# A change to a kernel

A Trainium2 kernel in raw Bass. Each change is traced through the code before it is run; then its result is given, and at the end why.

## The kernel

This version passes the check below. Parts that the changes do not touch are left out, as marked.

~~~python
from contextlib import ExitStack
import concourse.bass as bass
from concourse import mybir
F32 = mybir.dt.float32
F32R = mybir.dt.float32r
I32 = mybir.dt.int32
I16 = mybir.dt.int16
U16 = mybir.dt.uint16
U32 = mybir.dt.uint32
BF16 = mybir.dt.bfloat16
ALU = mybir.AluOpType
ACT = mybir.ActivationFunctionType
AX = mybir.AxisListType
ds = bass.ds
P = 128
NODES = 625
TILES = 5
FULL = TILES - 1
# ... lines 19 to 25 left out
DIM = 768
KD = DIM // P
WCOL = 384
# ... lines 29 to 37 left out
BACKS = 3
# ... lines 39 to 47 left out
EXPERTS = 8
# ... lines 49 to 56 left out
LOW_ROW = 32
CHOSEN = 2
MORE = NODES * CHOSEN // (SLOT_ROWS + 1)
XSLOTS = EXPERTS + MORE
CHOICES = TILES * CHOSEN
RING = 4
RAWS = 4
GHEADS, GCOL = 4, 256
# ... lines 65 to 76 left out
        self.slot = first % 2
# ... lines 78 to 80 left out
        self.eng, self.sem, self.before, self.n = eng, sem, 0, 0
# ... lines 82 to 87 left out
        self.start, self.per = self.before + self.n, per
        self.before, self.n = self.start + per * i, 0
    def leave(self, times):
        assert self.n == self.per, (self.n, self.per)
        self.before, self.n = self.start + self.per * times, 0
def build(nc, a, out):
    with ExitStack() as ctx:
        def dram(name, shape, dt):
            return nc.dram_tensor(name, shape, dt, kind="Internal").ap()
        def f32(ap):
            return ap.bitcast(F32)
        def sem(name):
            return ctx.enter_context(nc.semaphore(name))
        def sems(name, n):
            return [sem(f"{name}{k}") for k in range(n)]
# ... lines 103 to 127 left out
        W = [keep2(f"weight{s}", [P, UNIT]) for s in range(2)]
# ... lines 129 to 140 left out
        ps = ctx.enter_context(nc.psum_tensor("banks", [P, 8, BANK], F32))
        graph = ExitStack()
        gr, _ = allocator(graph)
# ... lines 144 to 157 left out
        with ExitStack() as here:
            srt, _ = allocator(here)
# ... lines 160 to 202 left out
        with ExitStack() as here:
            one, _ = allocator(here)
# ... lines 205 to 212 left out
        with ExitStack() as here:
            aj, _ = allocator(here)
# ... lines 215 to 217 left out
        with ExitStack() as here:
            ag, _ = allocator(here)
# ... lines 220 to 227 left out
        with ExitStack() as here:
            ma, _ = allocator(here)
# ... lines 230 to 263 left out
        with ExitStack() as here:
# ... lines 265 to 301 left out
            place = fe("place", [P, CHOICES], I32)
# ... lines 303 to 323 left out
            y_rows = bias_row
            mixer_in = fe("mixer_in", [P, 2, DIM], F32)
            in_gain, in_shift = [mixer_in[:, k, :] for k in range(2)]
        raw_ready = sems("raw_ready", 2)
# ... lines 328 to 362 left out
        part_out = sems("part_out", STAGES)
        part_in = sems("part_in", BACKS)
# ... lines 365 to 377 left out
        cleared = sem("cleared")
        chosen_ready = sem("chosen_ready")
        rank_full = sem("rank_full")
        placed = sem("placed")
        sent = sem("sent")
        slot_ready = [sems(f"slot_ready{n}_", 2) for n in range(2)]
        t_full = sems("t_full", 2)
        t_hi = sems("t_hi", 2)
        t_lo = sems("t_lo", 2)
        eraw_ready = [sems(f"eraw_ready{n}_", RAWS) for n in range(2)]
        e_hi = sems("e_hi", 2)
        e_lo = sems("e_lo", 2)
        e_used = sems("e_used", 2)
        h_full = sems("h_full", 2)
        h_act = sems("h_act", 2)
        y_full = sems("y_full", 2)
        y_used = sems("y_used", 2)
        y_out = [sems(f"y_out{n}_", 2) for n in range(2)]
        back = sems("back", TILES)
# ... lines 397 to 404 left out
        gat_in = sems("gat_in", 2)
        late_in = sems("late_in", 2)
# ... lines 407 to 431 left out
        LAYERS = [[(KD, P, HID0), (HC0, HP0, HID0B), (HB0, P, DIM)], [(KD, P, HID1), (HC1, P, DIM)]]
        PART = [[KD, HC0, HB0], [2, 3]]
        FULL_BANKS = [[[0], [1], [2, 3]], [[0, 1, 2], [3, 4]]]
# ... lines 435 to 439 left out
        def turns(n):
            return range(1 - len(LAYERS[n]), XSLOTS)
        def visits(n, turn):
            return [(l, v) for l in range(len(LAYERS[n])) for v in [turn + len(LAYERS[n]) - 1 - l] if 0 <= v < XSLOTS]
        def parts(n, l):
            return LAYERS[n][l][0] // PART[n][l]
        UNITS = [[(l, v, j) for turn in turns(n) for l, v in visits(n, turn) for j in range(parts(n, l))] for n in range(2)]
        SPLITS = [len(u) for u in UNITS]
        def unit_size(n, u):
            l = UNITS[n][u][0]
            return LAYERS[n][l][1], PART[n][l], LAYERS[n][l][2]
        def t_chunks(n, l):
            k_of, per = LAYERS[n][l][0], -(-LAYERS[n][l][0] // len(T_BANKS[n][l]))
            return [range(k, min(k + per, k_of)) for k in range(0, k_of, per)]
        def t_target(n, l, v, ks):
            if l == 0:
                return at(XT, slice(None), slice(ks[0], ks[-1] + 1), slice(v % 2 * P, (v % 2 + 1) * P))
            return at(hT, slice(0, LAYERS[n][l][1]), slice(H_AT[n][l] + ks[0], H_AT[n][l] + ks[-1] + 1))
        def t_source(n, l, bank, ks):
            return ps[0:LAYERS[n][l][1], bank, 0:len(ks) * P].rearrange("p (k n) -> p k n", k=len(ks))
        def full_cols(n, l):
            width = LAYERS[n][l][2] // len(FULL_BANKS[n][l])
            return [(bank, slice(c * width, (c + 1) * width), width) for c, bank in enumerate(FULL_BANKS[n][l])]
        def h_cols(n, l, cols):
            return slice(BIAS_AT[n][l] + cols.start, BIAS_AT[n][l] + cols.stop)
        def slot_at(base, v):
            return base[v * SLOT_ROWS:(v + 1) * SLOT_ROWS, :]
        RAW4, W4 = raw + raw_more, W + W_more
# ... lines 468 to 479 left out
        ROW_DONE = [max(i for i, (_, t) in enumerate(ROW_ORDER) if t == tile) + 1 for tile in range(TILES)]
        TR_BANKS = {TR_MIX_IN: [0, 1] * TILES, TR_MIX_OUT: [4, 5] * FULL + [5, 6]}
        TR_BANK = {start + i: bank for start, banks in TR_BANKS.items() for i, bank in enumerate(banks)}
# ... lines 483 to 485 left out
        GAT = [(GHEADS, 1, KD), (1, DIM // GCOL, GAT1 // P)]
# ... lines 487 to 493 left out
        places = [[held[0]] + back_pairs, held]
# ... lines 495 to 500 left out
        def mm3(pe, dst, s, m, start, stop, after=None):
# ... lines 502 to 506 left out
        def at(pair, *idx):
            return pair[0][idx], pair[1][idx]
        def kv_block(s, m):
            return slice((2 * s + m) * P, (2 * s + m + 1) * P)
        def kv_own(t):
            return t[:, :].rearrange("p (s x) -> p s x", s=2)[:, :, 0:2 * P].rearrange("p s (m y) -> p s m y", m=2)[:, :, :, 0:HEAD0]
        def kv_parts(bank):
            return [ps[:, bank, 0:4 * P].rearrange("p (s m h d) -> p s m h d", s=2, m=2, h=2)[:, :, :, h, :] for h in range(2)]
        def value_cols(col, t, h):
            return attnV[:, :, 3 * col:3 * col + 3, t * P + h * HEAD0:t * P + (h + 1) * HEAD0]
        def by_head(row):
            return row.rearrange("p (k s d) -> p s k d", k=3, s=2)
        def unit_view(slot, k, n, rows=P):
            return [w[0:rows, 0:k * n].rearrange("p (k n) -> p k n", k=k) for w in W4[slot]]
        def chunks(w):
            return w.rearrange("(k p) o -> p k o", p=P)
        def words(counts):
            return counts.rearrange("p g c -> p (g c)").bitcast(U32)
        def end_phase(eng, me, n):
            eng.drain().then_inc(ends[me], 1)
            for e in ends:
                if e != me:
                    eng.wait_ge(ends[e], n)
# ... lines 530 to 546 left out
        def _(sp):
            def load(u, src):
                if not (isinstance(u.n, int) and u.n < 2):
                    sp.wait_ge(unit_ready, u.n - 1)
                rows, k, n = src.shape
                dst = raw[u.slot][0:rows, 0:k * n].rearrange("p (k n) -> p k n", k=k)
                sp.dma_start(dst, src).then_inc(raw_ready[u.slot], 16)
            def store():
                for t in range(FULL):
                    sp.wait_ge(rows_done, t + 1)
                    sp.dma_start(out[t * P:(t + 1) * P, :], X[:, t, :]).then_inc(stored, 16)
                sp.wait_ge(rows_done, TILES)
                for rows in EVEN_ROWS:
                    sp.dma_start(out[FULL * P + rows.start:FULL * P + rows.stop, :], X[rows, FULL, :]).then_inc(stored, 16)
                sp.wait_ge(stored, 16 * (FULL + len(EVEN_ROWS)))
            x = a["x"]
            sp.dma_start(X[:, 0:FULL, :], x[0:FULL * P, :].rearrange("(t p) d -> p t d", p=P)).then_inc(x_in, 16)
            sp.wait_ge(pad_zero, 1)
            for rows in EVEN_ROWS:
                sp.dma_start(X[rows, FULL, :], x[FULL * P + rows.start:FULL * P + rows.stop, :]).then_inc(x_in, 16)
            for t, n in ((src_i, "src"), (dst_i, "dst"), (typ_i, "edge_type_8")):
                sp.dma_start(t[:, :], a[n].rearrange("(p c) -> p c", p=EDGE_ROWS)).then_inc(edges_in, 16)
# ... lines 569 to 574 left out
            sp.wait_ge(scattered, 16 * EDGE_COLS)
            sp.dma_start(sorted_sb[:, :], sorted_dram.rearrange("(p c) o -> p (c o)", p=P)).then_inc(sorted_in, 16)
# ... lines 577 to 584 left out
            def back_load(h):
                sp.dma_start(back_rows[h % BACKS][:, :, :].rearrange("p t n -> p (t n)"), product_dram[h]).then_inc(part_in[h % BACKS], 16)
            for h in range(2):
                relation_load(0, h)
            for h in range(HALVES):
                if h + 2 < HALVES:
                    relation_load(0, h + 2)
                if h == HALVES - 1:
                    for k in range(STAGES):
                        sp.wait_ge(part_out[k], 16 * len(range(k, TILES, STAGES)))
                    back_load(0)
                for t in range(TILES):
                    n = h * TILES + t
                    sp.wait_ge(part_hi, n + 1)
                    sp.dma_start(product_dram[h, :, t * WCOL:(t + 1) * WCOL], stage[n % STAGES]).then_inc(part_out[n % STAGES], 16)
            pair_load(U_ROOT2, "L0_gnn_root2")
            for k in range(STAGES):
                sp.wait_ge(part_out[k], 16 * (CHUNKS // STAGES))
            sp.wait_ge(part_full, CHUNKS)
            for h in range(1, HALVES):
                if h >= BACKS:
                    sp.wait_ge(agg_full, TILES * (h - BACKS + 1))
                back_load(h)
            for h in range(HALVES):
                relation_load(1, h)
            sp.wait_ge(c_added, RELS - 1)
            sp.dma_start(count_dram, adj[:, 0:TILES, :].rearrange("p t c -> p (t c)")).then_inc(c_out, 16)
            def expert_loads(n, weights):
                placed_seen = False
                for u, (l, v, j) in enumerate(UNITS[n]):
                    rows, k, cols = unit_size(n, u)
                    s = u % RAWS
                    if v >= EXPERTS and not placed_seen:
                        sp.wait_ge(placed, 2 * (n + 1))
                        placed_seen = True
                    expert = v if v < EXPERTS else sp.value_load(slot_expert[0:1, v:v + 1], min_val=0, max_val=EXPERTS - 1)
                    sp.wait_ge(e_lo[n], u + 1)
                    sp.dma_start(RAW4[s][0:rows, 0:k * cols].rearrange("p (k n) -> p k n", k=k),
                                 weights[l][ds(expert, 1), :, j * k:(j + 1) * k, :].rearrange("e p k o -> (e p) k o")).then_inc(eraw_ready[n][s], 16)
            w1 = a["L0_ffn_W1"].rearrange("e (k p) o -> e p k o", p=P)
            w2 = a["L0_ffn_W2"].rearrange("e (k p) o -> e p k o", p=HP0)
            w3 = a["L0_ffn_W3"].rearrange("e (k p) o -> e p k o", p=P)
            expert_loads(0, [w1, w2, w3])
            sp.wait_ge(e_lo[0], RAWS + SPLITS[0])
            with sp.Fori(0, 3) as i:
                for c in range(2):
                    load(Unit(U_MIX1 + c, i, 2), chunks(a["L1_mix_w_qkv"])[:, :, ds((2 * i + c) * WCOL, WCOL)])
            for c in range(2):
                load(Unit(U_MIX1 + 6 + c), chunks(a["L1_mix_w_proj"])[:, :, wcols(c)])
            for layer in range(2):
                units = DIM // GCOL if layer else GHEADS
                for first, name in ((U_XL, ("L1_gnn_W1", "L1_gnn_W2")), (U_SKIP, ("L1_gnn_Wr1", "L1_gnn_Wr2"))):
                    for c in range(units):
# ... lines 638 to 643 left out
        def _(pool):
            def split(u, n, rows=P):
                s = u.slot
# ... lines 647 to 649 left out
                hi, lo = at(W[s], slice(0, rows), slice(0, n))
                pool.tensor_tensor(hi, raw[s][0:rows, 0:n], zero_col[0:rows, :].broadcast_to([rows, n]), ALU.add).then_inc(hi_ready, 1)
                pool.wait_ge(hi_ready, u.n + 1)
                pool.tensor_tensor(lo, raw[s][0:rows, 0:n], f32(hi), ALU.subtract).then_inc(unit_ready, 1)
            def split_rest(first, times, per, n):
# ... lines 655 to 692 left out
            def expert_rows(n):
# ... lines 694 to 711 left out
                pool.sem_inc(e_lo[n], RAWS)
# ... lines 713 to 719 left out
                for b in range(2):
                    pool.wait_ge(y_out[n][b], 16 * len(range(b, XSLOTS, 2)))
                for t in range(TILES):
                    for k in range(CHOSEN):
                        j = t * CHOSEN + k
                        pool.indirect_dma_start(out=out_rows[n][k][:, t, :], out_offset=None, in_=slot_out_dram[n],
                                                in_offset=bass.IndirectOffsetOnAxis(ap=place[:, j:j + 1], axis=0)).then_inc(back[t], 16)
            after_phase(pool, 3)
            expert_rows(0)
            def lows(first, units):
                with pool.Fori(0, units // 2) as i:
                    for c in range(2):
                        u = Unit(first + c, i, 2)
                        n = unit_cols(first)
                        hi, lo = at(W[u.slot], slice(None), slice(0, n))
                        pool.wait_ge(hi_ready, u.n + 1)
                        pool.tensor_tensor(lo, raw[u.slot][:, 0:n], f32(hi), ALU.subtract).then_inc(unit_ready, 1)
# ... lines 737 to 742 left out
        def _(act):
# ... lines 744 to 767 left out
            act.activation(rfT[0][:, :], ps[:, RF_BANK, 0:FEATS], ACT.Copy).then_inc(rf_hi, 1)
            end_phase(act, "act", 1)
            act.wait_ge(consts, 14)
            act.dma_start(slot_rows_dram.rearrange("(s p) d -> p s d", p=P), zero_row[:, :].unsqueeze(1).broadcast_to([P, XSLOTS, DIM])).then_inc(cleared, 16)
            for j in range(SET):
                col, t = j // TILES, j % TILES
                act.wait_ge(prod_used, PR_V0 + j + 1)
                act.activation(value_cols(col, t, 0), by_head(v_f[j % 2]), ACT.Copy).then_inc(v_hi, 1)
# ... lines 776 to 788 left out
            def unit_hi(n):
                u = Unit(n)
                act.wait_ge(raw_ready[u.slot], u.loads)
                act.wait_ge(unit_used, n - 1)
                act.activation(W[u.slot][0][:, 0:unit_cols(n)], raw[u.slot][:, 0:unit_cols(n)], ACT.Copy).then_inc(hi_ready, 1)
# ... lines 794 to 796 left out
            for j in range(PAIRS):
# ... lines 798 to 802 left out
                act.activation(kvT_f, ps[:, O_BANKS.start, 0:2 * FEATS], ACT.Copy).then_inc(B_hi, 1)
# ... lines 804 to 811 left out
                act.activation(halves(attnT[0][:, j, :]), ps[:, O_BANKS, 0:HALF], ACT.Copy, scale=MIX0_SCALE).then_inc(C_hi, 1)
# ... lines 813 to 826 left out
            def split_hi(u):
                act.wait_ge(raw_ready[u.slot], u.loads)
                act.wait_ge(unit_used, u.n - 1)
                act.activation(W[u.slot][0][:, :], raw[u.slot][:, :], ACT.Copy).then_inc(hi_ready, 1)
            def part_rows_hi(layer, n):
                h, t = n // TILES, n % TILES
                act.wait_ge(part_full, layer * CHUNKS + n + 1)
                if layer == 0:
                    if n >= STAGES:
                        act.wait_ge(part_out[n % STAGES], 16 * (n // STAGES))
                    act.activation(stage[n % STAGES], ps[:, part_bank(layer, n), 0:WCOL], ACT.Copy).then_inc(part_hi, 1)
                else:
                    act.activation(held[h % 2][0][:, t, 0:WCOL], ps[:, part_bank(layer, n), 0:WCOL], ACT.Copy).then_inc(part_hi, 1)
            def part_back_hi(h):
                act.wait_ge(part_in[h % BACKS], 16 * (h // BACKS + 1))
                hi = places[0][h % BACKS][0]
                if h < BACKS:
                    act.activation(hi[:, :, WCOL:OCOL], f32(ones_r[:, 0:TILES * (OCOL - WCOL)]).rearrange("p (t n) -> p t n", t=TILES), ACT.Copy)
                act.activation(hi[:, :, 0:WCOL], back_rows[h % BACKS][:, :, :], ACT.Copy).then_inc(part_hi, 1)
            def convert(layer, r):
                for t in range(TILES):
                    if layer + r > 0:
                        act.wait_ge(agg_full, agg_number(layer, r - 1, 1, t) + 1)
                    act.activation(A_r[:, t, :, :], adj[:, r * TILES:(r + 1) * TILES, t * P:(t + 1) * P], ACT.Copy).then_inc(a_ready, 1)
# ... lines 851 to 874 left out
            def experts(n, router_w, router_b, out_bias, in_biases):
# ... lines 876 to 883 left out
                for l, src in enumerate(in_biases):
                    for row in (0, LOW_ROW):
                        act.dma_start(in_bias_f[row:row + EXPERTS, BIAS_AT[n][l]:BIAS_AT[n][l] + LAYERS[n][l][2]], src).then_inc(in_b_ready, 16)
                transposes_hi(TR_FFN[n])
                act.wait_ge(gate_arg, n + 1)
                act.activation(expo[:, :, :], diff[:, :, :], ACT.Exp).then_inc(gate_exp, 1)
                last = len(LAYERS[n]) - 1
                highs = groups = fulls = 0
                def high():
                    nonlocal highs
                    u = highs
                    if u < SPLITS[n]:
                        rows, k, cols = unit_size(n, u)
                        act.wait_ge(eraw_ready[n][u % RAWS], 16 * (u // RAWS + 1))
                        if u >= RING:
                            act.wait_ge(e_used[n], u - RING + 1)
                        act.activation(W4[u % RING][0][0:rows, 0:k * cols], RAW4[u % RAWS][0:rows, 0:k * cols], ACT.Copy).then_inc(e_hi[n], 1)
                        highs += 1
                def rows_in(v):
                    if v < XSLOTS:
                        act.dma_start(slot_in[v % 2][:, :], slot_at(slot_rows_dram, v)).then_inc(slot_ready[n][v % 2], 16)
                def transposed_hi(l, v):
                    nonlocal groups
                    for bank, ks in zip(T_BANKS[n][l], t_chunks(n, l)):
                        groups += 1
                        act.wait_ge(t_full[n], groups)
                        act.activation(t_target(n, l, v, ks)[0], t_source(n, l, bank, ks), ACT.Copy).then_inc(t_hi[n], 1)
                def hidden(l):
                    nonlocal fulls
                    for bank, cols, width in full_cols(n, l):
                        fulls += 1
# ... lines 915 to 920 stand in the diff
                    high()
                act.wait_ge(sent, 16 * CHOICES * (n + 1))
                for v in range(2):
                    rows_in(v)
                transposed_hi(0, 0)
                rows_in(2)
                for turn in turns(n):
                    for l, v in visits(n, turn):
                        if l > 0:
                            transposed_hi(l, v)
                    for i, (l, v) in enumerate(visits(n, turn)):
                        for j in range(parts(n, l)):
                            if l < last and j == parts(n, l) - 1:
                                hidden(l)
                            if l == 0 and j == NEXT_AFTER[n] and v + 1 < XSLOTS:
                                transposed_hi(0, v + 1)
                                rows_in(v + 3)
                            high()
                        if i == 0 and turn > 0:
                            rows_out(turn - 1)
                rows_out(XSLOTS - 1)
                if n == 0:
                    act.wait_ge(e_used[0], SPLITS[0])
                    for c in range(2):
                        unit_hi(U_MIX1 + c)
            experts(0, a["L0_ffn_Wg"], a["L0_ffn_bg"], a["L0_ffn_b3"], [a["L0_ffn_b1"], a["L0_ffn_b2"]])
            end_phase(act, "act", 4)
            for t, name in ((out_gain, "ln_out_g"), (out_shift, "ln_out_b")):
# ... lines 949 to 956 left out
            for n, (rows, start) in enumerate(((Q, PR_Q), (K, PR_K))):
# ... lines 958 to 966 left out
            for t in range(TILES):
                act.wait_ge(c_full, t + 1)
                act.activation(count[:, t, 0:FULL * P], ps[:, 4 + 2 * (t % 2), 0:FULL * P], ACT.Copy)
                act.activation(count[:, t, FULL * P:COLS], ps[:, 4 + 2 * (t % 2) + 1, 0:P], ACT.Copy).then_inc(c_done, 1)
# ... lines 971 to 981 left out
            def gat(layer):
                heads, units, kd = GAT[layer]
                tiles = heads * TILES
                heads_seen = layer * GHEADS
                seen = heads_seen * TILES
                XL, PT, a_row = ((XL1, PT1, a_row1), (XL2, PT2, a_row2))[layer]
                def xl_chunk(h, u, t):
                    n = (h * units + u) * TILES + t
                    act.wait_ge(xl_full, seen + n + 1)
                    if h >= len(XL):
                        act.wait_ge(o_full, seen + (h - len(XL) + 1) * TILES)
                    act.activation(XL[h % len(XL)][0][:, t, u * GCOL:(u + 1) * GCOL], ps[:, n % 2, 0:GCOL], ACT.Copy).then_inc(xl_hi, 1)
                def weights_hi(g):
                    act.wait_ge(pt_full, seen + g + 1)
                    r = len(PT)
                    if g >= r:
                        act.wait_ge(o_full, seen + g - r + 1)
                    hi = PT[g % r][0]
                    act.activation(hi[:, 0:FULL, :], ps[:, 4, 0:FULL * P].rearrange("p (t n) -> p t n", t=FULL), ACT.Copy)
                    act.activation(hi[:, FULL, :], ps[:, 5, 0:P], ACT.Copy).then_inc(pt_hi, 1)
                def output(g):
                    h, t = g // TILES, g % TILES
                    act.wait_ge(o_full, seen + g + 1)
                    act.wait_ge(inv_ready, seen + g + 1)
                    act.activation(wide[:, t, h * GCOL:(h + 1) * GCOL], ps[:, 6 + g % 2, 0:GCOL], ACT.Copy,
                                   scale=g_inv[:, g:g + 1]).then_inc(o_used, 1)
                def exponentials(g):
                    act.wait_ge(e_ready, seen + g + 1)
                    act.activation(g_e[g % 2][:, :], g_e[g % 2][:, :], ACT.Exp, bias=g_low[:, g % 2:g % 2 + 1], scale=-1.0).then_inc(e_exp, 1)
                def positive_part(g):
                    h, t = g // TILES, g % TILES
                    act.wait_ge(row_full, heads_seen + h + 1)
                    if g >= 2:
                        act.wait_ge(logit_ready, seen + g - 1)
# ... lines 1016 to 1028 left out
                if layer == 1:
                    act.wait_ge(xl_done, seen + heads * units * TILES)
# ... lines 1031 to 1062 left out
                act.wait_ge(xl_done, seen + heads * units * TILES)
# ... lines 1064 to 1084 left out
        def _(vec):
# ... lines 1086 to 1117 left out
            def tile_lo(start, t, kd=KD):
                for i, ks in enumerate(groups_of(kd)):
# ... lines 1120 to 1122 left out
                    hi, lo = at(into, slice(None), slice(k, k + n), slice(t * P, (t + 1) * P))
                    vec.tensor_tensor(lo, ps[:, tr_bank(g), 0:n * P].rearrange("p (k n) -> p k n", k=n), f32(hi), ALU.subtract).then_inc(tr_done, 1)
            def add_products(start, rows, bias=None, units=2, cols=WCOL, first=0):
                for j in range(first * TILES, units * TILES):
                    g = start + j
                    c, t = j // TILES, j % TILES
                    col = slice(c * cols, (c + 1) * cols)
# ... lines 1130 to 1207 left out
            for j in range(SET + 1):
                if j < SET:
                    col = j // TILES
# ... lines 1211 to 1214 left out
                if j > 0:
                    m = j - 1
                    col, t = m // TILES, m % TILES
                    vec.wait_ge(v_hi, m + 1)
                    hi, lo = [value_cols(col, t, h) for h in range(2)]
# ... lines 1220 to 1225 left out
            def key_features(j, n):
                t = KEY_TILES[n]
                hi, lo = [part[:, :, t, :].rearrange("p s t m -> p s (t m)") for part in phi_k]
                vec.wait_ge(B_hi, 4 * j + n + 1)
                vec.scalar_tensor_tensor(lo, ps[:, KEY_BANKS[n], 0:(t.stop - t.start) * FEATS], 0.0, f32(hi), ALU.max, ALU.subtract).then_inc(B_done, 1)
            def query_features(j, g):
                half, m = g // 2, g % 2
                hi, lo = at(phi_qT, slice(None), m, slice(None), cols_half(half))
# ... lines 1234 to 1246 left out
            def unit_lo(n):
                slot = n % 2
                hi, lo = at(W[slot], slice(None), slice(0, unit_cols(n)))
# ... lines 1250 to 1254 left out
            for j in range(PAIRS):
# ... lines 1256 to 1267 left out
                hi, lo = [halves(t[:, j, :]) for t in attnT]
# ... lines 1269 to 1297 left out
            def part_rows_lo(n):
                h, t = n // TILES, n % TILES
                hi, lo = held[h % 2]
                vec.wait_ge(part_hi, CHUNKS + HALVES + n + 1)
                vec.tensor_tensor(lo[:, t, :], ps[:, part_bank(1, n), 0:WCOL], f32(hi[:, t, 0:WCOL]), ALU.subtract).then_inc(part_lo, 1)
            def part_back_lo(h):
                hi, lo = places[0][h % BACKS]
# ... lines 1305 to 1368 left out
            def experts(n):
# ... lines 1370 to 1381 left out
                low = slice(LOW_ROW, LOW_ROW + EXPERTS)
                vec.tensor_tensor(in_bias[low, 0:biased], in_bias_f[low, 0:biased], f32(in_bias[low, 0:biased]), ALU.subtract).then_inc(in_b_ready, 1)
# ... lines 1384 to 1390 left out
                if n == 1:
                    order.step(vec.tensor_reduce(total[:, :], scores[:, :, :], AX.X, ALU.max))
                    order.wait()
                    vec.tensor_tensor(diff[:, :, :], scores[:, :, :], total[:, :].unsqueeze(2).broadcast_to(every), ALU.subtract).then_inc(gate_arg, 1)
# ... lines 1395 to 1422 left out
                if n == 0:
                    vec.tensor_tensor(diff[:, :, :], scores[:, :, :], top[0][:, :, 0].unsqueeze(2).broadcast_to(every), ALU.subtract).then_inc(gate_arg, 1)
# ... lines 1425 to 1463 left out
                last = place_f[:, CHOSEN * FULL:CHOICES]
                order.step(vec.scalar_tensor_tensor(last, last, is_node[:, :], pad_place[:, :], ALU.mult, ALU.add))
                order.wait()
                vec.tensor_copy(place[:, :], place_f[:, :]).then_inc(placed, 1)
# ... lines 1468 to 1477 left out
                weights = share[:, :].unsqueeze(2).broadcast_to(every)
# ... lines 1479 to 1485 left out
                if n == 0:
# ... lines 1487 to 1490 left out
                    order.step(vec.tensor_tensor(comb[:, :, :], comb[:, :, :], weights, ALU.mult))
# ... lines 1492 to 1504 left out
                add_products(PR_FFN[n], X)
                last = len(LAYERS[n]) - 1
                lows = groups = 0
                def low():
                    nonlocal lows
                    u = lows
                    if u < SPLITS[n]:
                        rows, k, cols = unit_size(n, u)
                        hi, lo = at(W4[u % RING], slice(0, rows), slice(0, k * cols))
                        vec.wait_ge(e_hi[n], u + 1)
                        vec.tensor_tensor(lo, RAW4[u % RAWS][0:rows, 0:k * cols], f32(hi), ALU.subtract).then_inc(e_lo[n], 1)
                        lows += 1
                def transposed_lo(l, v):
                    nonlocal groups
                    for bank, ks in zip(T_BANKS[n][l], t_chunks(n, l)):
                        groups += 1
# ... lines 1521 to 1532 stand in the diff
                for turn in turns(n):
# ... lines 1534 to 1541 stand in the diff
                    for l, v in visits(n, turn):
                        for j in range(parts(n, l)):
                            if l == 0 and j == NEXT_AFTER[n] and v + 1 < XSLOTS:
                                transposed_lo(0, v + 1)
# ... lines 1546 to 1552 stand in the diff
            def expert_sums(n, t):
                rows = slice(0, LAST if t == FULL else P)
                vec.wait_ge(back[t], 16 * CHOSEN * (n + 1))
                for k in range(CHOSEN):
                    ins = vec.scalar_tensor_tensor(X[rows, t, :], out_rows[n][k][rows, t, :], gate[rows, t, k:k + 1], X[rows, t, :], ALU.mult, ALU.add)
                    if n == 0 or k == 0:
# ... lines 1559 to 1565 left out
            for t in range(TILES):
# ... lines 1567 to 1573 left out
                order.step(vec.scalar_tensor_tensor(XM[:, t, :], X[:, t, :], mv[:, t, 0:1], in_gain, ALU.subtract, ALU.mult))
# ... lines 1575 to 1633 left out
            def gat(layer):
                heads, units, kd = GAT[layer]
                tiles = heads * TILES
                heads_seen = layer * GHEADS
                seen = heads_seen * TILES
                XL, PT, a_row = ((XL1, PT1, a_row1), (XL2, PT2, a_row2))[layer]
                width = units * GCOL
                def xl_chunk(h, u, t):
                    n = (h * units + u) * TILES + t
                    vec.wait_ge(xl_hi, seen + n + 1)
                    chunk = ps[:, n % 2, 0:GCOL]
                    hi, lo = at(XL[h % len(XL)], slice(None), t, slice(u * GCOL, (u + 1) * GCOL))
                    order.step(vec.tensor_tensor(lo, chunk, f32(hi), ALU.subtract))
                    if n > 0:
                        vec.wait_ge(xl_done, seen + n)
                    for k in range(2):
                        sums = part_of[k][:, t, u:u + 1] if units > 1 else alpha[k][h % 2][:, t:t + 1]
                        col = slice((h * units + u) * GCOL, (h * units + u + 1) * GCOL)
# ... lines 1652 to 1656 left out
                def diagonal(h):
                    vec.wait_ge(xl_done, seen + (h + 1) * units * TILES)
# ... lines 1659 to 1669 left out
                def logits(g):
                    h, t, s = g // TILES, g % TILES, g % 2
                    vec.wait_ge(row_full, heads_seen + h + 1)
                    vec.wait_ge(relu_ready, seen + g + 1)
                    if g >= 2:
                        vec.wait_ge(p_ready, seen + g - 1)
                    e = g_e[s]
                    vec.scalar_tensor_tensor(halves(e[:, :]), ps[:, 2:4, 0:HALF], -SLOPE, halves(g_relu[s][:, :]),
                                             ALU.mult, ALU.subtract).then_inc(logit_ready, 1)
                    vec.wait_ge(logit_ready, seen + g + 1)
                    vec.tensor_tensor_reduce(e[:, :], e[:, :], absent[:, t, :], 1.0, 3e38, ALU.add, ALU.min,
                                             g_low[:, s:s + 1]).then_inc(e_ready, 1)
                def weights(g):
# ... lines 1683 to 1687 left out
                def weights_lo(g):
                    vec.wait_ge(pt_hi, seen + g + 1)
                    hi, lo = PT[g % len(PT)]
# ... lines 1691 to 1797 left out
                for j in range(heads * TILES):
                    n = PR_SKIP[0] + j
                    t, cols = j % TILES, slice(j // TILES * GCOL, (j // TILES + 1) * GCOL)
# ... lines 1801 to 1818 left out
        def _(pe):
# ... lines 1820 to 1993 left out
            def means(layer, r, unit_done):
                for c in range(2):
                    for t in range(TILES):
# ... lines 1997 to 2005 left out
                        hi, lo = places[layer][(2 * r + c) % len(places[layer])]
# ... lines 2007 to 2032 left out
            def experts(n):
# ... lines 2034 to 2047 left out
                per = CHOSEN * EXPERTS
# ... lines 2049 to 2063 left out
                last = len(LAYERS[n]) - 1
                units = groups = fulls = outputs = 0
                unit_open = False
                group_of, full_of, bank_until = {}, {}, {}
                def first_after_unit(ins):
                    nonlocal unit_open
                    if unit_open:
                        ins.then_inc(e_used[n], 1)
                        unit_open = False
                def transposes_of(l, v):
# ... lines 2074 to 2078 left out
                    rows = LAYERS[n][l][1]
                    for bank, ks in zip(T_BANKS[n][l], t_chunks(n, l)):
                        if bank in bank_until:
                            pe.wait_ge(t_lo[n], bank_until[bank])
                        for i, k in enumerate(ks):
                            src = slot_in[v % 2][:, k * rows:(k + 1) * rows] if l == 0 else h_rows[:, h_cols(n, l - 1, slice(k * rows, (k + 1) * rows))]
                            ins = pe.transpose(ps[0:rows, bank, i * P:(i + 1) * P], src, ident[:, :])
# ... lines 2086 to 2089 left out
                        bank_until[bank] = groups
                    group_of[l, v] = groups
                def layer(l, v):
                    nonlocal units, fulls, outputs, unit_open
                    banks = full_cols(n, l)
                    if l < last:
                        for c, (bank, cols, width) in enumerate(banks):
                            if v > 0:
                                pe.wait_ge(h_act[n], full_of[l, v - 1] - len(banks) + c + 1)
                            bias = in_bias[:, BIAS_AT[n][l] + cols.start:BIAS_AT[n][l] + cols.stop]
                            ins = pe.matmul(ps[:, bank, 0:width], slot_hot[:, v, :], bias, start=True, stop=False)
                            if c == 0:
                                first_after_unit(ins)
                    k_of, rows, _ = LAYERS[n][l]
                    for j in range(parts(n, l)):
                        pe.wait_ge(e_lo[n], RAWS + units + 1)
                        _, per, cols_of = unit_size(n, units)
                        w = unit_view(units % RING, per, cols_of, rows)
                        if j == 0:
                            pe.wait_ge(t_lo[n], group_of[l, v])
                        for k in range(per):
                            chunk = j * per + k
                            if l == 0:
                                s = at(XT, slice(None), chunk, slice(v % 2 * P, (v % 2 + 1) * P))
                            else:
                                s = at(hT, slice(0, rows), H_AT[n][l] + chunk)
                            for c, (bank, cols, width) in enumerate(banks):
                                if l == last and chunk == 0 and v > 0:
                                    pe.wait_ge(y_used[n], 2 * (v - 1) + c + 1)
                                begin = l == last and chunk == 0
                                ins = mm3(pe, ps[:, bank, 0:width], s, at(w, slice(None), k, cols), begin, chunk == k_of - 1,
                                          e_used[n] if unit_open else None)
                                unit_open = False
                                if chunk == k_of - 1:
                                    ins.then_inc(y_full[n] if l == last else h_full[n], 1)
                                    fulls += l < last
                        units += 1
                        unit_open = True
                        if l == 0 and j == NEXT_AFTER[n] and v + 1 < XSLOTS:
                            transposes_of(0, v + 1)
                    if l < last:
# ... lines 2131 to 2133 left out
                for turn in turns(n):
                    for l, v in visits(n, turn):
                        if l > 0:
                            transposes_of(l, v)
                    for l, v in visits(n, turn):
                        layer(l, v)
                pe.drain().then_inc(e_used[n], 1)
# ... lines 2141 to 2193 left out
            def gat(layer):
                heads, units, kd = GAT[layer]
                tiles = heads * TILES
                heads_seen = layer * GHEADS
                seen = heads_seen * TILES
                XL, PT = ((XL1, PT1), (XL2, PT2))[layer]
                def xl_chunk(h, u, t):
# ... lines 2201 to 2204 left out
                    if n >= 2:
                        pe.wait_ge(xl_done, seen + n - 1)
# ... lines 2207 to 2213 left out
                def source_row(h):
                    pe.wait_ge(diag_ready, seen + (h + 1) * TILES)
                    if h > 0:
                        pe.wait_ge(logit_ready, seen + h * TILES)
# ... lines 2218 to 2220 left out
                def weights_t(g):
                    pe.wait_ge(p_ready, seen + g + 1)
                    if g > 0:
                        pe.wait_ge(pt_done, seen + g)
# ... lines 2225 to 2227 left out
                def output(g):
                    h = g // TILES
                    pe.wait_ge(pt_done, seen + g + 1)
                    ring = (2, 1)[layer]
                    if g >= ring:
                        pe.wait_ge(o_used, seen + g - ring + 1)
                    cols = (GCOL, WCOL)[layer]
                    for c in range(units * GCOL // cols):
                        for t in range(TILES):
                            ins = mm3(pe, ps[:, 6 + (g % 2 if layer == 0 else c), 0:cols], at(PT[g % len(PT)], slice(None), t),
                                      at(XL[h % len(XL)], slice(None), t, slice(c * cols, (c + 1) * cols)), t == 0, t == FULL)
                    ins.then_inc(o_full, 1)
# ... lines 2240 to 2315 left out
~~~

## The check

Each version is built for the chip and then run in the instruction-level simulator with its race detector on. The run must end, and the outputs must be finite and agree with the reference within bounds. A version can fail by a data race, a semaphore race, a deadlock, NaN or inf, wrong values, a read of memory that it has not written, or a refusal by the build. The simulator fills memory that was never written with NaN and refuses most reads of bytes that still belong to an earlier tile.

## Change 1, to the kernel above

~~~diff
--- before.py
+++ after.py
@@ -915,6 +915,11 @@
                         act.wait_ge(h_full[n], fulls)
                         act.activation(h_rows[:, h_cols(n, l, cols)], ps[:, bank, 0:width], ACT.Gelu).then_inc(h_act[n], 1)
                 def rows_out(v):
+                    if v >= 2:
+                        act.wait_ge(y_out[n][v % 2], 16 * (v // 2))
+                    for c, (bank, cols, width) in enumerate(full_cols(n, last)):
+                        act.wait_ge(y_full[n], 2 * v + c + 1)
+                        act.activation(y_rows[v % 2][:, cols], ps[:, bank, 0:width], ACT.Copy).then_inc(y_used[n], 1)
                     act.wait_ge(y_used[n], 2 * (v + 1))
                     act.dma_start(slot_at(slot_out_dram[n], v), y_rows[v % 2]).then_inc(y_out[n][v % 2], 16)
                 for _ in range(RING):
@@ -1521,12 +1526,6 @@
                         vec.wait_ge(t_hi[n], groups)
                         hi, lo = t_target(n, l, v, ks)
                         vec.tensor_tensor(lo, t_source(n, l, bank, ks), f32(hi), ALU.subtract).then_inc(t_lo[n], 1)
-                def output(v):
-                    if v >= 2:
-                        vec.wait_ge(y_out[n][v % 2], 16 * (v // 2))
-                    for c, (bank, cols, width) in enumerate(full_cols(n, last)):
-                        vec.wait_ge(y_full[n], 2 * v + c + 1)
-                        vec.tensor_copy(y_rows[v % 2][:, cols], ps[:, bank, 0:width]).then_inc(y_used[n], 1)
                 for _ in range(RING):
                     low()
                 transposed_lo(0, 0)
@@ -1534,8 +1533,6 @@
                     for l, v in visits(n, turn):
                         if l > 0:
                             transposed_lo(l, v)
-                    if turn > 0:
-                        output(turn - 1)
                     if turn > turns(n)[0]:
                         low()
                     lows_left = sum(parts(n, l) for l, _ in visits(n, turn)) - 1
@@ -1546,7 +1543,6 @@
                             if lows_left > 0:
                                 low()
                                 lows_left -= 1
-                output(XSLOTS - 1)
                 if n == 0:
                     for c in range(2):
                         unit_lo(U_MIX1 + c)
~~~

### Trace

1. The hunks in order.
- Hunk 1, Scalar `rows_out(v)`: adds the wait on `y_out[n][v % 2]`, two waits on `y_full[n]`, and two Copy activations from the last layer's PSUM banks ([2,3] for n=0, [3,4] for n=1) into `y_rows[v % 2]`, each incrementing `y_used[n]`.
- Hunk 2, Vector: deletes `output(v)`.
- Hunk 3, Vector: deletes `output(turn - 1)` at the start of a turn.
- Hunk 4, Vector: deletes `output(XSLOTS - 1)`.

2. Operands. A Scalar read of fp32 PSUM with an SBUF destination is legal. `cols` and `width` come from `full_cols(n, last)`, and `last` is set before any call. The name `ps` is used by the same engine elsewhere. Closed.

3. Does the count of `y_used` still hold? Each call gives two increments, from one engine only. The remaining `act.wait_ge(y_used[n], 2 * (v + 1))` makes the Scalar queue wait for both copies before its `dma_start`. For v=2 the wait `y_out[n][0] >= 16` precedes the overwrite of `y_rows[0]`, whose store was issued by rows_out(0) on the same queue. Only one store is in flight on each semaphore, so the full 16 is meaningful. No race here.

4. PSUM: could the copy meet PE writes in the same bank? PE starts the next last layer after `pe.wait_ge(y_used[n], 2 * (v - 1) + c + 1)`, column by column, and each copy waits for its own `y_full`. Closed by those two lines.

5. Position is what has changed. Vector performed output(turn-1) before the turn's `low()` calls. Scalar performs it at `if i == 0 and turn > 0: rows_out(turn - 1)`, after every part of the first visit, including `hidden(l)` and each `high()`. Question: does anything in that first visit need PE to have passed a `y_used` wait?

6. n=0. `PART[0] = [KD, HC0, HB0]`, so each layer has one unit. A middle turn T has visits (0,T+2), (1,T+1), (2,T). In the i=0 visit `hidden(0)` needs `h_full` of layer 0, which PE reaches in that turn without a further `y_used` wait. The `high()` after unit q handles u=q+4 and waits `e_used >= q+1`. That increment comes at the latest from layer 1's bias matmul through `first_after_unit(ins)`, which waits only for an older `h_act`. In turn XSLOTS-2 the first visit is l=1 with three units left, q included, so q+4 exceeds SPLITS-1 and `high()` does nothing. In turn XSLOTS-1 there is none either. n=0 runs through.

7. n=1. Two layers; `PART[1] = [2, 3]`, KD=6, so layer 0 has three units. Turn T visits (0,T+1) then (1,T), and l=1 is `last`. Four highs are made beforehand, so again the `high()` after unit q handles u=q+4 and waits `e_used[1] >= q+1`. PE signals unit q only on the first instruction after it. Let q be the third unit of layer 0 (j=2).

8. The next PE instruction after that q is either a transpose of `transposes_of(0, v + 1)`, if `NEXT_AFTER[1]` is 2, or the first matmul of layer(1,T). There is no bias matmul for `l == last`. That matmul carries the increment through `mm3(..., e_used[n] if unit_open else None)`, but ahead of it in program order stands `pe.wait_ge(y_used[n], 2 * (v - 1) + c + 1)` with v=T, c=0: y_used >= 2T-1. Before rows_out(T-1), Scalar has completed rows_out(0..T-2), which gives y_used = 2T-2. One is missing.

9. Could `NEXT_AFTER[1] == 2` save it? `NEXT_AFTER` is not printed. If it is 0 or 1, the cycle closes at T=1: y_used is 0 and 1 is needed. If it is 2, the transposes may close the unit early, but they are guarded by `v + 1 < XSLOTS`. At T = XSLOTS-2, layer 0 handles v = XSLOTS-1 and no transpose follows. What remains after q is layer 1 for two slots, 2 * HC1/3 units. HC1 is not printed. Layer 0's output spans three banks of at most 512 fp32, as the Trainium skill's PSUM page limits a matmul output; three being needed suggests a HID1 above 1024, hence three or more units per slot. Two per slot already make q+4 <= SPLITS-1, so `high()` really waits.

10. Lines 2131 to 2133, in and after `if l < last:`, are left out. `full_of[l, v]` has to be set there and the first transposes started; an extra `e_used` increment there would be a second closing path, beside `unit_open`, which nothing printed suggests.

11. The cycle: Scalar `high()` waits for `e_used[1]`; PE's increment sits behind its `y_used[1]` wait; `y_used[1]` comes only from rows_out(T-1), later on Scalar's in-order queue. Vector cannot help, since its producer was deleted in hunks 2 to 4.

12. Ranking: steps 2 to 4 leave no race or value fault, and layer set n=0 completes. The circular wait in n=1 arises on every schedule, at turn 1 or by turn XSLOTS-2 at the latest. The forecast is a deadlock among Scalar, PE and, behind them, the rest.

Verdict before the run: it deadlocks (chance of passing: 8 in 100).

### Result

The version deadlocked.

~~~text
DeadlockException: Deadlock detected!
simulate(): machine quiescent with 55 timeline(s) still parked — deadlock:
  core 0 I-10668: parked on SemWait { wait: SyncWait { sync_type: semaphore, id: 198, ant_name: Some("e_hi1"), wait_mode: sem_ge_imm, wait_value: Some(16), wait_reg: None }, receive_overhead_ns: 7 }
  core 0 I-23538: parked on SemWait { wait: SyncWait { sync_type: semaphore, id: 210, ant_name: Some("y_used1"), wait_mode: sem_ge_imm, wait_value: Some(1), wait_reg: None }, receive_overhead_ns: 29 }
[cut]
~~~

## Trying a fix

Step 11's cycle at step 9's T=1. `y_used1` >= 1 is PE's wait before layer(1,1); `e_hi1` >= 16 is Vector's `low()` for u=15, whose `high()` Scalar likely holds on `e_used[1]`. Scalar's line is cut. The moved copies need `rows_out`'s call before the turn's units.

~~~diff
--- before.py
+++ after.py
@@ -934,5 +934,7 @@
                         if l > 0:
                             transposed_hi(l, v)
-                    for i, (l, v) in enumerate(visits(n, turn)):
+                    if turn > 0:
+                        rows_out(turn - 1)
+                    for l, v in visits(n, turn):
                         for j in range(parts(n, l)):
                             if l < last and j == parts(n, l) - 1:
@@ -942,6 +944,4 @@
                                 rows_in(v + 3)
                             high()
-                        if i == 0 and turn > 0:
-                            rows_out(turn - 1)
                 rows_out(XSLOTS - 1)
                 if n == 0:
~~~

At the start of turn T, PE can finish layer(last, T-1) without further highs, so `y_full` arrives. Both `y_used` increments then precede any `high()` that needs PE beyond its `y_used` wait. The `l > 0` transposes of the turn stay ahead of the copies, as they did on Vector. Counts and the `y_out` guard are unchanged. The remaining risk is that `y_rows` aliases `bias_row`, whose unprinted readers now share it with another engine. Chance of passing: 88 in 100.

The patched version passed the check.

The run confirms that the early copies end the deadlock and that no race follows; the patched version was not run on a chip. The patch cures the fault and keeps the copies on Scalar. It gives up the later place of the store, after the first visit. "need `rows_out`'s call before the turn's units" is too strict: for n=1 the code asks only for a call before the `high()` after layer 0's third unit. The `high()` that Scalar "likely" held and the `bias_row` readers rest on unprinted text and left-out lines.

## Why change 1 failed

The deciding rule comes from the code and the Trainium skill's PSUM page: the ScalarE queue is strict FIFO and MATMULs keep program order, so a wait that needs a later instruction of its own queue never ends. Before the change, `output(turn - 1)` stood on Vector ahead of that turn's `low()` calls, and Scalar's late `rows_out` only waited and stored. A chip would hang too (not run).

The trace in hindsight. The forecast was right. Steps 8, 9 and 11 hold and decided it: PE needs `y_used` >= 2T-1 where Scalar has supplied 2T-2.

Recounted: q+4 with `e_used` >= q+1 gives u=15 and 12 for q=11. For n=0, three units remain in turn XSLOTS-2, so q+4 is SPLITS+1 and `high()` does nothing.

Step 9 rested on the left-out `NEXT_AFTER` and on a guess at HC1. The stop at turn 1 fits an entry of 0 or 1, since 2 would probably have let the transposes close the unit (the lines that would do so are left out), and u=15 fits three units of layer 1 per slot. Step 10 left lines 2131 to 2133 open; the stop shows that no increment there broke the cycle. Moving the call in the patched version was enough to pass, so the cycle hid no second fault that the check sees.

To carry over. When a PSUM evacuation moves to another engine's queue, check at its new place whether an earlier wait on that queue needs an increment which PE issues only after waiting for the evacuation's own semaphore. Do this for each layer set, since the one with a bias matmul between can be free of the cycle.
